# A change to a kernel

A Trainium2 kernel in Tile for eight cores. Each change is traced through the code before it is run; then its result is given, and at the end why.

## The inputs

From the reference program:

~~~python
kernel_name = 'mk_seq_postln_d1_jaxref_r4_5de41b'
~~~

The reference program's inputs, by name, type and shape, before any split over the cores:

~~~text
L0_attn_embedded: bfloat16 [8, 512, 256]
L0_attn_Wq: bfloat16 [256, 256]
L0_attn_bq: bfloat16 [256]
L0_attn_Wk: bfloat16 [256, 256]
L0_attn_bk: bfloat16 [256]
L0_attn_Wv: bfloat16 [256, 256]
L0_attn_bv: bfloat16 [256]
L0_attn_gamma: bfloat16 [256]
L0_attn_beta: bfloat16 [256]
L0_ffn_w1_w: bfloat16 [1024, 256]
L0_ffn_w1_s: bfloat16 [1024]
L0_ffn_w2_w: bfloat16 [1024, 256]
L0_ffn_w2_s: bfloat16 [1024]
L0_ffn_h1_w: bfloat16 [1024, 1024]
L0_ffn_h1_s: bfloat16 [1024]
L0_ffn_h2_w: bfloat16 [1024, 1024]
L0_ffn_h2_s: bfloat16 [1024]
L0_ffn_w3_w: bfloat16 [256, 1024]
L0_ffn_w3_s: bfloat16 [256]
~~~

## The kernel

This version passes the check below.

~~~python
import concourse.bass as bass
from concourse import mybir
from concourse.masks import make_identity
BF = mybir.dt.bfloat16
F32 = mybir.dt.float32
ACT = mybir.ActivationFunctionType
ALU = mybir.AluOpType
AX = mybir.AxisListType
def input_shard_spec():
    return {"L0_attn_embedded": (("core_a", "core_b", "hbm"), None, None)}
def kernel(tc, ins, outs):
    nc = tc.nc
    out = outs[0]
    x_d = ins["L0_attn_embedded"][0]
    SC = 1.0 / float(512.0 ** 0.5)
    EPS = 1e-5
    from contextlib import ExitStack
    with ExitStack() as es:
        cp = es.enter_context(tc.sbuf_pool(name="consts", bufs=1))
        wp = es.enter_context(tc.sbuf_pool(name="weights", bufs=1))
        ap_ = es.enter_context(tc.sbuf_pool(name="acts", bufs=1))
        pp = es.enter_context(tc.sbuf_pool(name="probs", bufs=4))
        tp = es.enter_context(tc.sbuf_pool(name="tmp", bufs=2))
        ps_s = es.enter_context(tc.psum_pool(name="ps_s", bufs=3))
        ps_t = es.enter_context(tc.psum_pool(name="ps_t", bufs=3))
        ps_a = es.enter_context(tc.psum_pool(name="ps_a", bufs=1))
        ps_m = es.enter_context(tc.psum_pool(name="ps_m", bufs=1))
        ET = mybir.EngineType
        es.enter_context(tc.manual_schedule(engines={ET.PE, ET.Activation, ET.DVE, ET.Pool, ET.SP}))
        wz = cp.tile([128, 512], BF, name="wz")
        nc.vector.memset(wz[:], 0.0)
        def warm(n=1):
            wm = ps_m.tile([128, 256], F32, name="mm")
            for _ in range(n):
                nc.tensor.matmul(wm[:], wz[:, 0:128], wz[:, 0:256], start=True, stop=True)
        warm(18)
        wqP = wp.tile([128, 2, 16, 32], BF, name="wqP")
        wkP = wp.tile([128, 2, 16, 32], BF, name="wkP")
        nc.gpsimd.memset(wqP[:], 0.0)
        nc.vector.memset(wkP[:], 0.0)
        def wload(name, d, rows, cols):
            t = wp.tile([128, cols // 128, rows], BF, name=name)
            nc.sync.dma_start_transpose(out=t[:], in_=d)
            return t
        xT = wload("xT", x_d, 512, 256)
        wqT = wload("wqT", ins["L0_attn_Wq"][:, :], 256, 256)
        wkT = wload("wkT", ins["L0_attn_Wk"][:, :], 256, 256)
        wvT = wload("wvT", ins["L0_attn_Wv"][:, :], 256, 256)
        w1T = wload("w1T", ins["L0_ffn_w1_w"][:, :], 1024, 256)
        w2T = wload("w2T", ins["L0_ffn_w2_w"][:, :], 1024, 256)
        h1T = wload("h1T", ins["L0_ffn_h1_w"][:, :], 1024, 1024)
        h2T = wload("h2T", ins["L0_ffn_h2_w"][:, :], 1024, 1024)
        w3T = wload("w3T", ins["L0_ffn_w3_w"][:, :], 256, 1024)
        brow = cp.tile([1, 2, 16, 32], BF, name="brow")
        nc.vector.memset(brow[:], 0.0)
        nc.vector.memset(brow[:, 1, :, 16:17], 1.0)
        nc.scalar.dma_start(out=brow[:, 0, :, 0:16], in_=ins["L0_attn_bq"][:].rearrange("(o h d) -> o h d", o=1, d=16))
        nc.scalar.dma_start(out=brow[:, 1, :, 0:16], in_=ins["L0_attn_bk"][:].rearrange("(o h d) -> o h d", o=1, d=16))
        bvb = cp.tile([128, 256], BF, name="bvb")
        nc.scalar.dma_start(out=bvb[:], in_=ins["L0_attn_bv"][:].partition_broadcast(128))
        x_sb = ap_.tile([128, 4, 256], BF, name="x_sb")
        scr = cp.tile([16, 128], BF, name="scr")
        s1r = cp.tile([128, 1024], BF, name="s1r")
        s2r = cp.tile([128, 1024], BF, name="s2r")
        gam = cp.tile([128, 256], BF, name="gam")
        bet = cp.tile([128, 256], BF, name="bet")
        w3s = cp.tile([128, 256], BF, name="w3s")
        ident = cp.tile([128, 128], BF, name="ident")
        make_identity(nc, ident[:])
        one1 = cp.tile([1, 1], BF, name="one1")
        nc.vector.memset(one1[:], 1.0)
        mps = [cp.tile([128, 4, 32], BF, name="mpad%d" % i) for i in range(4)]
        for m_ in mps:
            nc.vector.memset(m_[:], 0.0)
        vone = cp.tile([128, 32], BF, name="vone")
        nc.vector.memset(vone[:], 0.0)
        nc.vector.memset(vone[:, 16:17], 1.0)
        mhalf = cp.tile([128, 1], F32, name="mhalf")
        nc.vector.memset(mhalf[:], -0.5)
        def padw(P_, T_, eng):
            o, i = P_[:, :, :, 0:16], T_[:].rearrange("p a (h d) -> p a h d", d=16)
            if eng is nc.scalar:
                eng.copy(o, i)
            else:
                eng.tensor_copy(o, i)
        bps = ps_m.tile([128, 8], F32, name="mm")
        for j in range(2):
            for g in range(4):
                nc.tensor.matmul(bps[:, 4 * j + g:4 * j + g + 1],
                                 brow[:, j, 4 * g:4 * g + 4, :].rearrange("p h d -> p (h d)"), one1[:],
                                 start=True, stop=True)
        bcol = cp.tile([128, 8], F32, name="bcol")
        nc.vector.tensor_copy(bcol[:], bps[:])
        scol = cp.tile([128, 16], F32, name="scol")
        def mk_scol():
            sps = ps_m.tile([128, 16], BF, name="mm")
            nc.tensor.transpose(sps[:], scr[:], ident[0:16, 0:16])
            nc.vector.tensor_copy(scol[:], sps[:])
        qT = ap_.tile([128, 4, 512], BF, name="qT")
        kT = ap_.tile([128, 4, 512], BF, name="kT")
        qA = ap_.tile([128, 4, 512], BF, name="qA")
        vF = ap_.tile([128, 4, 16, 32], BF, name="vF")
        vZ = ap_.tile([128, 4, 16, 32], BF, name="vZ")
        nc.gpsimd.memset(vF[:], 0.0)
        nc.gpsimd.memset(vF[:, :, :, 16:17], 1.0)
        nc.gpsimd.memset(vZ[:], 0.0)
        nc.gpsimd.dma_start(out=x_sb[:], in_=x_d.rearrange("(t p) c -> p t c", p=128))
        nc.gpsimd.dma_start(out=s1r[:], in_=ins["L0_ffn_w1_s"][:].partition_broadcast(128))
        nc.gpsimd.dma_start(out=s2r[:], in_=ins["L0_ffn_w2_s"][:].partition_broadcast(128))
        for i, n in enumerate(["h1_s", "h2_s"]):
            nc.gpsimd.dma_start(out=scr[8 * i:8 * i + 8, :], in_=ins["L0_ffn_" + n][:].rearrange("(a b) -> a b", b=128))
        nc.gpsimd.dma_start(out=gam[:], in_=ins["L0_attn_gamma"][:].partition_broadcast(128))
        nc.gpsimd.dma_start(out=bet[:], in_=ins["L0_attn_beta"][:].partition_broadcast(128))
        nc.gpsimd.dma_start(out=w3s[:], in_=ins["L0_ffn_w3_s"][:].partition_broadcast(128))
        def proj_qk(dst, wP, j, g, pool, nm, eng):
            p = pool.tile([128, 512], F32, name=nm)
            for a in range(2):
                nc.tensor.matmul(p[:], wP[:, a, 4 * g:4 * g + 4, :].rearrange("p h d -> p (h d)"), xT[:, a, :],
                                 start=(a == 0), stop=(a == 1))
            bias = bcol[:, 4 * j + g:4 * j + g + 1]
            if eng is nc.scalar:
                nc.scalar.activation(dst[:, g, :], p[:], ACT.Identity, bias=bias)
            else:
                nc.vector.tensor_scalar(out=dst[:, g, :], in0=p[:], scalar1=bias, scalar2=None, op0=ALU.add)
        def proj_half(dst, wP, j, g, f):
            c = slice(256 * f, 256 * f + 256)
            p = ps_t.tile([128, 256], F32, name="st")
            for a in range(2):
                nc.tensor.matmul(p[:], wP[:, a, 4 * g:4 * g + 4, :].rearrange("p h d -> p (h d)"), xT[:, a, c],
                                 start=(a == 0), stop=(a == 1))
            nc.scalar.activation(dst[:, g, c], p[:], ACT.Identity, bias=bcol[:, 4 * j + g:4 * j + g + 1])
        def proj_v(kt):
            p = ps_t.tile([128, 256], F32, name="st")
            for a in range(2):
                nc.tensor.matmul(p[:], xT[:, a, kt * 128:(kt + 1) * 128], wvT[:, a, :], start=(a == 0), stop=(a == 1))
            vr = tp.tile([128, 256], BF, name="vr")
            nc.scalar.copy(vr[:], p[:])
            h = lambda t: t.rearrange("p (h d) -> p h d", d=16)
            nc.gpsimd.tensor_tensor(out=vZ[:, kt, :, 0:16], in0=h(vr[:]), in1=h(bvb[:]), op=ALU.add)
            nc.gpsimd.tensor_copy(vF[:, kt, :, 0:16], vZ[:, kt, :, 0:16])
        def s_head(u, hh):
            g, qt = divmod(u, 4)
            r = slice(32 * hh, 32 * hh + 32)
            s = ps_s.tile([128, 512], F32, name="s")
            nc.tensor.matmul(s[:], qT[r, g, qt * 128:(qt + 1) * 128], kT[r, g, :], start=True, stop=True)
            nc.vector.tensor_reduce(out=mps[u % 4][:, hh, 16:17], in_=s[:], axis=AX.X, op=ALU.max, negate=True)
        def q_part(u):
            g, qt = divmod(u, 4)
            c = slice(qt * 128, qt * 128 + 128)
            p = ps_m.tile([128, 128], F32, name="mm")
            nc.tensor.matmul(p[:], mps[u % 4][:].rearrange("p h d -> p (h d)"), ident[:], start=True, stop=False)
            nc.tensor.matmul(p[:], ident[:], qT[:, g, c], start=False, stop=True)
            nc.scalar.copy(qA[:, g, c], p[:])
        avs = [None] * 4
        Ps = {}
        def t_head(u, hh):
            g, qt = divmod(u, 4)
            c = slice(qt * 128, qt * 128 + 128)
            if hh == 0:
                Ps[u] = pp.tile([128, 4, 4, 128], BF, name="P")
            r = slice(32 * hh, 32 * hh + 32)
            st = ps_t.tile([128, 4, 128], F32, name="st")
            for kt in range(4):
                nc.tensor.matmul(st[:, kt, :], kT[r, g, kt * 128:(kt + 1) * 128], qA[r, g, c], start=True, stop=True)
            nc.scalar.activation(Ps[u][:, hh], st[:], ACT.Exp, scale=SC)
        def quad(si, u, hs):
            tiles = []
            for i in si:
                uu, hh = divmod(i, 4)
                g, qt = divmod(uu, 4)
                r = slice(32 * hh, 32 * hh + 32)
                s_ = ps_s.tile([128, 512], F32, name="s")
                nc.tensor.matmul(s_[:], qT[r, g, qt * 128:(qt + 1) * 128], kT[r, g, :], start=True, stop=True)
                tiles.append((uu, hh, s_))
            if hs:
                g, qt = divmod(u, 4)
                c = slice(qt * 128, qt * 128 + 128)
                if hs[0] == 0:
                    Ps[u] = pp.tile([128, 4, 4, 128], BF, name="P")
                late = not si and hs[0] == 2
                sts = [(ps_s if late else ps_t).tile([128, 4, 128], F32, name="s" if late else "st") for _ in hs]
                for kt in range(4):
                    for hh, st in zip(hs, sts):
                        r = slice(32 * hh, 32 * hh + 32)
                        nc.tensor.matmul(st[:, kt, :], kT[r, g, kt * 128:(kt + 1) * 128], qA[r, g, c], start=True, stop=True)
                for hh, st in zip(hs, sts):
                    nc.scalar.activation(Ps[u][:, hh], st[:], ACT.Exp, scale=SC)
            for uu, hh, s_ in tiles:
                nc.vector.tensor_reduce(out=mps[uu % 4][:, hh, 16:17], in_=s_[:], axis=AX.X, op=ALU.max, negate=True)
        Pms = {}
        def mask(u):
            g, qt = divmod(u, 4)
            Pms[u] = pp.tile([128, 4, 128], BF, name="Pm")
            nc.gpsimd.affine_select(out=Pms[u][:], in_=Ps[u][:, :, qt, :], pattern=[[0, 4], [-1, 128]],
                                    compare_op=ALU.is_ge, fill=0.0, base=0, channel_multiplier=1)
        def av_part(u):
            g, qt = divmod(u, 4)
            if qt == 0:
                avs[g] = ps_a.tile([128, 512], F32, name="av")
            av = avs[g]
            c = slice(qt * 128, qt * 128 + 128)
            P, Pm = Ps.pop(u), Pms.pop(u)
            mms = [(kt, "F" if kt > qt else "1", False) for kt in range(4)] + [(qt, "Z", True)]
            for n, (kt, w, masked) in enumerate(mms):
                for hh in range(4):
                    r = slice(32 * hh, 32 * hh + 32)
                    W = vone[:] if w == "1" else (vF if w == "F" else vZ)[:, kt, 4 * g + hh, :]
                    nc.tensor.matmul(av[r, c], W, Pm[:, hh, :] if masked else P[:, hh, kt, :],
                                     start=(n == 0), stop=(n == 4), skip_group_check=True)
        x1 = ap_.tile([128, 4, 256], BF, name="x1")
        x1T = ap_.tile([128, 2, 512], BF, name="x1T")
        xb = ap_.tile([128, 4, 256], F32, name="xb")
        def stats(src):
            st6 = tp.tile([128, 6], F32, name="st6")
            mv = tp.tile([128, 2], F32, name="mv")
            rs = tp.tile([128, 1], F32, name="rs")
            nc.vector.bn_stats(st6[:], src)
            nc.vector.bn_aggr(mv[:], st6[:])
            nc.vector.tensor_scalar(out=rs[:], in0=mv[:, 1:2], scalar1=EPS, scalar2=None, op0=ALU.add)
            nc.gpsimd.tensor_tensor(out=rs[:], in0=rs[:], in1=mhalf[:], op=ALU.pow)
            return mv, rs
        def z_steps(g):
            fast = g > 0
            T = {}
            def tr():
                T["zt"] = tp.tile([128, 16, 32], F32, name="zt")
                nc.vector.transpose(out=T["zt"][:], in_=avs[g][:].rearrange("p (t j) -> p j t", j=16))
            def rec():
                T["rd"] = tp.tile([128, 16, 1], F32, name="rd")
                nc.vector.reciprocal(T["rd"][:], T["zt"][:, :, 16:17])
            eng = nc.vector if fast else nc.gpsimd
            def mul():
                T["y"] = tp.tile([128, 16, 16], F32, name="y")
                eng.tensor_tensor(out=T["y"][:], in0=T["zt"][:, :, 0:16], in1=T["rd"][:].to_broadcast([128, 16, 16]), op=ALU.mult)
                T["yf"] = T["y"][:].rearrange("p j d -> p (j d)")
            def add():
                eng.tensor_tensor(out=T["yf"], in0=T["yf"], in1=x_sb[:, g, :], op=ALU.add)
            def mkstats(key, nm):
                def bn():
                    T["st6"] = tp.tile([128, 6], F32, name="st6")
                    nc.vector.bn_stats(T["st6"][:], T[key])
                def agg():
                    T["mv"] = tp.tile([128, 2], F32, name="mv")
                    nc.vector.bn_aggr(T["mv"][:], T["st6"][:])
                def rs():
                    T["rs"] = tp.tile([128, 1], F32, name="rs")
                    nc.vector.tensor_scalar(out=T["rs"][:], in0=T["mv"][:, 1:2], scalar1=EPS, scalar2=None, op0=ALU.add)
                    nc.gpsimd.tensor_tensor(out=T["rs"][:], in0=T["rs"][:], in1=mhalf[:], op=ALU.pow)
                def nmr():
                    T["nm"] = tp.tile([128, 1], F32, name="nm")
                    nc.vector.scalar_tensor_tensor(out=T["nm"][:], in0=T["mv"][:, 0:1], scalar=-1.0, in1=T["rs"][:],
                                                   op0=ALU.mult, op1=ALU.mult)
                return [bn, agg, rs] + ([nmr] if nm else [])
            def yn():
                T["yn"] = tp.tile([128, 256], F32, name="yn")
                T["ynf"] = T["yn"][:]
            def n1f():
                yn()
                nc.vector.scalar_tensor_tensor(out=T["ynf"], in0=T["yf"], scalar=T["mv"][:, 0:1], in1=gam[:],
                                               op0=ALU.subtract, op1=ALU.mult)
            def n2f():
                nc.vector.scalar_tensor_tensor(out=T["ynf"], in0=T["ynf"], scalar=T["rs"][:], in1=xb[:, g, :],
                                               op0=ALU.mult, op1=ALU.add)
            def n3f():
                nc.vector.tensor_scalar(out=x1[:, g, :], in0=T["ynf"], scalar1=T["mv"][:, 0:1], scalar2=T["rs"][:],
                                        op0=ALU.subtract, op1=ALU.mult)
            def n1s():
                yn()
                nc.scalar.activation(T["ynf"], T["yf"], ACT.Identity, bias=T["nm"][:], scale=T["rs"][:])
            def n2s():
                nc.gpsimd.tensor_tensor(out=T["ynf"], in0=T["ynf"], in1=gam[:], op=ALU.mult)
                nc.gpsimd.tensor_tensor(out=T["ynf"], in0=T["ynf"], in1=xb[:, g, :], op=ALU.add)
            def n3s():
                nc.scalar.activation(x1[:, g, :], T["ynf"], ACT.Identity, bias=T["nm"][:], scale=T["rs"][:])
            def pt():
                T["p"] = ps_m.tile([128, 2, 128], BF, name="mm")
                for a in range(2):
                    nc.tensor.transpose(T["p"][:, a, :], x1[:, g, a * 128:(a + 1) * 128], ident[:])
            def cp_():
                nc.scalar.copy(x1T[:, :, g * 128:(g + 1) * 128], T["p"][:])
            def nop():
                pass
            N = [nop]
            if fast:
                return ([tr, rec, mul, add] + mkstats("yf", False) + N + [n1f, n2f] + mkstats("ynf", False) + N * 2
                        + [n3f] + N * 3 + [pt, cp_])
            return ([tr, rec, mul, add] + N * 2 + mkstats("yf", True)[:3] + N + mkstats("yf", True)[3:] + N + [n1s, n2s] + N * 2
                    + mkstats("ynf", True)[:3] + N + mkstats("ynf", True)[3:] + N + [n3s] + N + [pt, cp_])
        hA = ap_.tile([128, 8, 512], BF, name="hA")
        hB = ap_.tile([128, 8, 512], BF, name="hB")
        mine = ap_.tile([128, 4, 256], BF, name="mine")
        w1S = wp.tile([128, 2, 1024], BF, name="w1S")
        w2S = wp.tile([128, 2, 1024], BF, name="w2S")
        def l1(tk, ots, pool, nm):
            w = tk.stop - tk.start
            n = len(ots)
            T = {}
            def mm():
                T["ab"] = pool.tile([128, 2, n, w], F32, name=nm)
                for j, W in enumerate((w1S, w2S)):
                    for i, ot in enumerate(ots):
                        for a in range(2):
                            nc.tensor.matmul(T["ab"][:, j, i, :], W[:, a, ot * 128:ot * 128 + 128], x1T[:, a, tk],
                                             start=(a == 0), stop=(a == 1))
            def act():
                T["t"] = tp.tile([128, n, w], F32, name="si", bufs=3)
                nc.scalar.activation(T["t"][:], T["ab"][:, 0], ACT.Tanh, scale=0.5)
            def dve():
                T["u"] = tp.tile([128, n, w], F32, name="su", bufs=3)
                nc.vector.scalar_tensor_tensor(out=T["u"][:], in0=T["t"][:], scalar=1.0, in1=T["ab"][:, 0],
                                               op0=ALU.add, op1=ALU.mult)
            def pool_():
                nc.vector.scalar_tensor_tensor(out=hA[:, ots[0]:ots[0] + n, tk], in0=T["ab"][:, 1], scalar=0.5, in1=T["u"][:],
                                               op0=ALU.mult, op1=ALU.mult)
            return [mm, act, dve, pool_]
        def l1e(tk, ots, pool, nm):
            n, w = len(ots), tk.stop - tk.start
            T = {}
            def mm():
                T["ab"] = pool.tile([128, 2, n, w], F32, name=nm)
                for j, W in enumerate((w1S, w2S)):
                    for i, ot in enumerate(ots):
                        for a in range(2):
                            nc.tensor.matmul(T["ab"][:, j, i, :], W[:, a, ot * 128:ot * 128 + 128], x1T[:, a, tk],
                                             start=(a == 0), stop=(a == 1))
            def ev():
                T["c"] = tp.tile([128, 2, n, w], BF, name="eab", bufs=2)
                nc.scalar.copy(T["c"][:], T["ab"][:])
            def act():
                T["t"] = tp.tile([128, n, w], BF, name="et", bufs=2)
                nc.scalar.activation(T["t"][:], T["c"][:, 0], ACT.Tanh, scale=0.5)
            def pool_():
                T["u"] = tp.tile([128, n, w], BF, name="eu", bufs=2)
                nc.gpsimd.tensor_scalar(out=T["u"][:], in0=T["t"][:], scalar1=0.5, scalar2=0.5, op0=ALU.mult, op1=ALU.add)
                nc.gpsimd.tensor_tensor(out=T["u"][:], in0=T["u"][:], in1=T["c"][:, 0], op=ALU.mult)
            def dve():
                nc.vector.tensor_tensor(out=hA[:, ots[0]:ots[0] + n, tk], in0=T["c"][:, 1], in1=T["u"][:], op=ALU.mult)
            return [mm, ev, act, pool_, dve]
        def hid(f, src, W, dst, so, o2):
            tk = slice(f * 256, f * 256 + 256)
            p = ps_t.tile([128, 2, 256], F32, name="st")
            for i in range(2):
                ot = 2 * o2 + i
                for k in range(8):
                    nc.tensor.matmul(p[:, i, :], W[:, k, ot * 128:ot * 128 + 128], src[:, k, tk], start=(k == 0), stop=(k == 7))
            for i in range(2):
                ot = 2 * o2 + i
                nc.scalar.activation(dst[:, ot, tk], p[:, i, :], ACT.Gelu, scale=scol[:, so + ot:so + ot + 1])
        hP = ap_.tile([128, 8, 256], BF, name="hP")
        def hid_pre(g, q):
            p = ps_t.tile([128, 2, 128], F32, name="st")
            for i in range(2):
                for k in range(8):
                    nc.tensor.matmul(p[:, i, :], h1T[:, k, (2 * q + i) * 128:(2 * q + i) * 128 + 128],
                                     hA[:, k, 128 * g:128 * g + 128], start=(k == 0), stop=(k == 7))
            nc.vector.tensor_copy(hP[:, 2 * q:2 * q + 2, 128 * g:128 * g + 128], p[:])
        def hid_g(g, q, pool, nm):
            tk = slice(128 * g, 128 * g + 128)
            p = pool.tile([128, 2, 128], F32, name=nm)
            for i in range(2):
                for k in range(8):
                    nc.tensor.matmul(p[:, i, :], h2T[:, k, (2 * q + i) * 128:(2 * q + i) * 128 + 128],
                                     hB[:, k, tk], start=(k == 0), stop=(k == 7))
            for i in range(2):
                ot = 2 * q + i
                nc.scalar.activation(hA[:, ot, tk], p[:, i, :], ACT.Gelu, scale=scol[:, 8 + ot:9 + ot])
        def gelu_pre(q):
            for ot in (2 * q, 2 * q + 1):
                nc.scalar.activation(hB[:, ot, 0:256], hP[:, ot, :], ACT.Gelu, scale=scol[:, ot:ot + 1])
        w3S = wp.tile([128, 8, 256], BF, name="w3S")
        def w3_mm(o, g, ks):
            if ks[0] == 0:
                nc.tensor.matmul(o[:], ident[:], x1[:, g, :], start=True, stop=False)
            for k in ks:
                nc.tensor.matmul(o[:], hA[:, k, g * 128:g * 128 + 128], w3S[:, k, :], start=False, stop=(k == 7))
        def w3_fin(os_, gs):
            st6 = [tp.tile([128, 6], F32, name="st6") for _ in gs]
            mv = [tp.tile([128, 2], F32, name="mv") for _ in gs]
            rs = [tp.tile([128, 1], F32, name="rs") for _ in gs]
            R = range(len(gs))
            for i in R:
                nc.vector.bn_stats(st6[i][:], os_[i][:])
            for i in R:
                nc.vector.bn_aggr(mv[i][:], st6[i][:])
            for i in R:
                nc.vector.tensor_scalar(out=rs[i][:], in0=mv[i][:, 1:2], scalar1=EPS, scalar2=None, op0=ALU.add)
            for i in R:
                nc.gpsimd.tensor_tensor(out=rs[i][:], in0=rs[i][:], in1=mhalf[:], op=ALU.pow)
            for i in R:
                nc.vector.tensor_scalar(out=mine[:, gs[i], :], in0=os_[i][:], scalar1=mv[i][:, 0:1], scalar2=rs[i][:],
                                        op0=ALU.subtract, op1=ALU.mult)
        every = ap_.tile([128, 8, 4, 256], BF, name="every")
        def send(g0, n):
            dst = every[:, :, g0:g0 + n, :]
            with tc.collective(replica_groups=[list(range(8))], shared_outs=[dst], sems=1) as cc:
                (recv,) = cc.sems
                cc.remote_dma_broadcast_einops(dst.rearrange("p r t c -> p r (t c)"),
                                               mine[:, g0:g0 + n, :].rearrange("p t c -> p (t c)"),
                                               remote_sem=recv, repeat="R p f -> S p R f")
                cc.wait_inc(recv, 16, acquire=[dst])
            for g in range(g0, g0 + n):
                nc.sync.dma_start(out=out[:, 128 * g:128 * g + 128, :].rearrange("r p c -> p r c"), in_=every[:, :, g, :])
        padw(wqP, wqT, nc.vector)
        padw(wkP, wkT, nc.vector)
        proj_qk(qT, wqP, 0, 0, ps_s, "s", nc.scalar)
        p0 = ps_t.tile([128, 512], F32, name="st")
        for a in range(2):
            nc.tensor.matmul(p0[:], wkP[:, a, 0:4, :].rearrange("p h d -> p (h d)"), xT[:, a, :], start=(a == 0), stop=(a == 1))
        nc.vector.tensor_scalar(out=kT[:, 0, 0:256], in0=p0[:, 0:256], scalar1=bcol[:, 4:5], scalar2=None, op0=ALU.add)
        nc.scalar.activation(kT[:, 0, 256:512], p0[:, 256:512], ACT.Identity, bias=bcol[:, 4:5])
        for hh in range(4):
            s_head(0, hh)
        proj_v(0)
        for hh in range(4):
            s_head(1, hh)
            if hh == 1:
                q_part(0)
                proj_v(1)
        s_head(2, 0)
        s_head(2, 1)
        later = [[] for _ in range(64 + 40)]
        for i, kt in ((0, 2), (2, 3)):
            later[i].append(lambda kt=kt: proj_v(kt))
        for i, g, d in ((1, 1, 1), (10, 2, 3), (24, 3, 3)):
            for n in range(4):
                dst, wP, j, f = (kT, wkP, 1, n) if n < 2 else (qT, wqP, 0, n - 2)
                later[i + d * n].append(lambda dst=dst, wP=wP, j=j, g=g, f=f: proj_half(dst, wP, j, g, f))
        later[22].append(mk_scol)
        for q in range(16):
            j, a, hf = q // 8, (q // 4) % 2, q % 4
            later[8 + 2 * q].append(lambda j=j, a=a, c=slice(256 * hf, 256 * hf + 256): nc.gpsimd.tensor_tensor(
                out=(w1S, w2S)[j][:, a, c], in0=(w1T, w2T)[j][:, a, c], in1=(s1r, s2r)[j][:, c], op=ALU.mult))
        for g in range(4):
            later[12 * g].append(lambda g=g: nc.gpsimd.tensor_tensor(
                out=xb[:, g, :], in0=x_sb[:, g, :], in1=bet[:], op=ALU.add))
        def fold3(k):
            nc.gpsimd.tensor_tensor(out=w3S[:, k, :], in0=w3T[:, k, :], in1=w3s[:], op=ALU.mult)
        E0, H0, E1 = (44, 46, 48, 50), (56, 58, 60, 62), (57, 59, 61, 63)
        zend = []
        for g in range(4):
            base = 16 * g + 18
            st = z_steps(g)
            while (base + len(st) - 2) % 4 != 2:
                st.insert(-2, lambda: None)
            for i, f in enumerate(st):
                later[base + i].append(f)
            zend.append(base + i)
        for p, s0 in enumerate(E0):
            for d, f in zip((0, 0, 1, 2, 4), l1e(slice(0, 128), [2 * p, 2 * p + 1], ps_s, "s")):
                later[s0 + d].append(f)
        for p, s0 in enumerate(H0):
            later[s0].append(lambda p=p: hid_pre(0, p))
        for p, s0 in enumerate(E1):
            for i, f in enumerate(l1(slice(128, 256), [2 * p, 2 * p + 1], ps_s, "s")):
                later[s0].append(f)
        last = 72
        assert len(later) > max(zend)
        WARM = (0, 0)
        for u in range(18):
            for d in range(2):
                i0 = 4 * u + 2 * d + 10
                if WARM[0] <= u < WARM[1]:
                    warm(2)
                quad([i for i in (i0, i0 + 1) if i < 64], u, [2 * d, 2 * d + 1] if u < 16 else [])
                if d == 0 and u + 1 < 16:
                    q_part(u + 1)
                if d == 1 and u < 16:
                    mask(u)
                if d == 1 and 1 <= u <= 16:
                    av_part(u - 1)
                for f in later[4 * u + 2 * d] + later[4 * u + 2 * d + 1]:
                    f()
        for l in later[72:last]:
            for f in l:
                f()
        fl = [f for l in later[max(last, 72):] for f in l]
        def nxt(n):
            for _ in range(n):
                if fl:
                    fl.pop(0)()
        def l1g(g, p, pool=ps_s, nm="s"):
            for f in l1(slice(128 * g, 128 * g + 128), [2 * p, 2 * p + 1], pool, nm):
                f()
        for q in range(4):
            hid_pre(1, q)
            gelu_pre(q)
            nxt((4, 3, len(fl) - 2, 0)[q])
        for p in range(4):
            l1g(2, p, *((ps_s, "s") if p < 3 else (ps_t, "st")))
        nxt(99)
        for k in range(8):
            fold3(k)
        for o2 in range(4):
            hid(0, hB, h2T, hA, 8, o2)
            l1g(3, o2)
        def w3_all(g):
            o = ps_s.tile([128, 256], F32, name="s")
            w3_mm(o, g, range(8))
            w3_fin([o], [g])
            send(g, 1)
        w3_all(0)
        for o2 in range(4):
            hid(1, hA, h1T, hB, 0, o2)
        w3_all(1)
        for q in range(4):
            hid_g(2, q, ps_t, "st")
        hid_g(3, 0, ps_t, "st")
        w3_all(2)
        for q in range(1, 4):
            hid_g(3, q, ps_t, "st")
        w3_all(3)
~~~

## The check

Each version is built for the chip and then run in the instruction-level simulator with its race detector on. The run must end, and the outputs must be finite and agree with the reference within bounds. A version can fail by a data race, a semaphore race, a deadlock, NaN or inf, wrong values, a read of memory that it has not written, or a refusal by the build. The simulator fills memory that was never written with NaN and refuses most reads of bytes that still belong to an earlier tile. Tile gives a tile its slot at its first write; tiles of one tag take their slots in the order in which the code first writes them, while other ready work may be reordered; a deadlock over slots is found when the kernel is built. The race detector takes semaphore waits and drains, with what follows from them, as order. Queue order serves between TensorE's matmuls and transposes, except in the row-tile case below; on another engine it does not order a compute instruction's write after an earlier compute instruction's read, whatever the distance. It also counts as data races, when nothing orders them, two engines on one PSUM bank and 32-partition quadrant, reads included; two matmuls from different row tiles of one tiling mode into one bank and quadrant; and two Pool instructions in which different Q7 cores both read or both write the same 16 partitions, the cores being counted from each operand's start partition. A wait on an engine's compute instruction covers its earlier compute instructions. Most reads of SBUF or PSUM bytes last written under another tensor's name are refused, padding included.

## Change 1, to the kernel above

~~~diff
--- before.py
+++ after.py
@@ -435,7 +435,7 @@
                 out=xb[:, g, :], in0=x_sb[:, g, :], in1=bet[:], op=ALU.add))
         def fold3(k):
             nc.gpsimd.tensor_tensor(out=w3S[:, k, :], in0=w3T[:, k, :], in1=w3s[:], op=ALU.mult)
-        E0, H0, E1 = (44, 46, 48, 50), (56, 58, 60, 62), (57, 59, 61, 63)
+        E0, H0, E1 = (44, 45, 46, 48), (59, 61, 62, 63), (54, 56, 57, 58)
         zend = []
         for g in range(4):
             base = 16 * g + 18
~~~

### Trace

1. There is one hunk. It alters the start slots of three lists of deferred work. E0 (`l1e`, tokens 0:128) goes from 44, 46, 48, 50 to 44, 45, 46, 48. H0 (`hid_pre(0, p)`) goes from 56, 58, 60, 62 to 59, 61, 62, 63. E1 (`l1`, tokens 128:256) goes from 57, 59, 61, 63 to 54, 56, 57, 58. Touched: reads of `x1T`, `hA` and `hP`; tags `s` and `st` (3 banks each), `eab`, `et`, `eu` (2 slots each), `si`, `su` (3 each). No shape changes.

2. E0 against its producer. For g=0, `base` is 18 and the slow list has 26 entries. 18+24=42 and 42%4 is 2, so nothing is inserted. `pt` sits at 42 and `cp_` at 43. The first E0 matmuls at 44 follow `cp_`, so `x1T[:, :, 0:128]` is written before they read it.

3. Does the tighter E0 spacing starve `eab`, with `bufs=2`? With `zip((0, 0, 1, 2, 4), ...)`, `ev` is at 44, 45, 46, 48 and `dve` at 48, 49, 50, 52. The third `ev` (46) needs the first `eab`, whose last reader is `dve` of p=0 at 48. ScalarE therefore stops at 46 until VectorE reaches 48.
   - VectorE first has the `rs` step of z(1) at 46 and the reduces of heads 58 and 59.
   - Those heads need `s` banks. In the order 54, 55, p0, p1, 56, 57, p2, 58, 59 with three banks, heads 58 and 59 take the banks of 56 and 57, which VectorE itself frees.
   - `pool_` of p=0 at 46 needs the Tanh at 45, which is ahead of the stopped `ev`. `mask(11)` needs Exps that are also ahead of it.
   
   No path leads back to the stopped `ev`.

4. The fourth `ev` at 48 waits for `dve` of p=1 at 49, in the same iteration, which needs `pool_` at 47. `et` is freed by `pool_` two pairs back (46 before the Tanh at 47). `eu` of p=0 is freed at 48, where p=0's `dve` is listed before p=2's `pool_`. No cycle appears here either.

5. H0: `hid_pre(0, p)` reads `hA[:, k, 0:128]` for all eight k. The last write is p=3's `dve` at 48+4=52, and the first read is at 59. Each `st` bank is emptied by `nc.vector.tensor_copy(hP[...])`. The pair at 62 and 63 takes two of three banks. `gelu_pre(0)` reads `hP` after the loop. H0 holds.

6. E1 against its producer. For g=1, `base` is 16+18=34. The fast list is 4 steps, 3 statistics, 1 nop, `n1f`, `n2f`, 3 statistics, 2 nops, `n3f`, 3 nops, `pt`, `cp_`: 21 entries. `while (base + len(st) - 2) % 4 != 2` finds 34+19=53, remainder 1, and inserts one entry. Now 34+20=54, remainder 2. So `pt` is at 54 and `cp_` at 55. The old first E1 slot, 57, was after 55; the new one, 54, is before it.

7. Does one slot group's internal order rescue it? Slot 54 is u=13, d=1, run by `for f in later[4 * u + 2 * d] + later[4 * u + 2 * d + 1]`. `later[54]` holds `pt` (appended in the z loop) and then all four `l1` functions of p=0. `later[55]` holds `cp_` and comes after. So `mm` with `x1T[:, a, tk]`, tk=128:256, is traced before `nc.scalar.copy(x1T[:, :, g * 128:(g + 1) * 128], ...)` for g=1.

8. Did anything else write those bytes? `x1T` comes from `ap_` with `bufs=1`, and its only writer is `cp_`. Only columns 0:128 were written, at slot 43. Dependencies follow the code's order, so `cp_` becomes a write after the read and is made to wait for the matmuls; it cannot supply them. PE and ScalarE are both in `manual_schedule`, and no reordering turns a later write into an earlier one.

9. Consequence: the moving operand of those matmuls is never-written SBUF. Its NaN fill would pass through Tanh into `hA[:, 0:2, 128:256]`, then `hid_pre(1, q)` and the output. The other E1 starts, 56, 57 and 58, follow `cp_` and are sound; each frees its `s` bank and its `si` and `su` in the same call.

10. Weighing: the `eab` wait closes without a cycle, and the order between the matmul and `cp_` leaves no race. The read at slot 54 is certain on every schedule and is met before any NaN reaches an output. The forecast is a read of unwritten memory, with NaN as the nearest alternative name for the same fault.

Verdict before the run: it reads memory that it has not written, or goes out of bounds (chance of passing: 3 in 100).

### Result

The version read memory that it had not written, or went out of bounds.

~~~text
concourse.bass_interp.WorkerFailure: Worker process crashed during simulation: 1 (exit code 1), 2 (exit code 1), 3 (exit code 1), 4 (exit code 1), 5 (exit code 1), 6 (exit code 1), 7 (exit code 1), 8 (exit code 1)
Worker 1 raised RuntimeError: Attempt to read data for sbuf tensor x1T_229 (id: 43) accessed memory that's uninitialized
(The other workers' errors are in this exception's `raised`, and on stderr.)
~~~

## Trying a fix

Steps 7 to 9 found this fault: the refused read of `x1T_229` is the slot-54 `mm` of E1 ahead of `cp_` in `later[55]`. A repair must put that start behind `cp_`; 55 is the earliest such slot, and the other new starts stay.

~~~diff
--- before.py
+++ after.py
@@ -436,5 +436,5 @@
         def fold3(k):
             nc.gpsimd.tensor_tensor(out=w3S[:, k, :], in0=w3T[:, k, :], in1=w3s[:], op=ALU.mult)
-        E0, H0, E1 = (44, 45, 46, 48), (59, 61, 62, 63), (54, 56, 57, 58)
+        E0, H0, E1 = (44, 45, 46, 48), (59, 61, 62, 63), (55, 56, 57, 58)
         zend = []
         for g in range(4):
~~~

The z loop fills `later[55]` before the E1 loop does, so `cp_` for g=1 is traced before the four `l1` functions, and columns 128:256 are written before they are read. The two late `s` tiles of that half are emptied by Exps already in order, and `l1` frees its own bank. The remaining risk is the `eab` wait of the tighter E0; its chain runs only to earlier work, so passing is likely. Chance of passing: 92 in 100.

The patched version passed the check.

The run confirms that the read of unwritten `x1T` is gone and that no second fault lay behind it; the patched version was not run on a chip. The words above that the chain of the `eab` wait runs only to earlier work are not right: the third `ev`, at 46, waits for `dve` of p=0 at 48, and the fourth, at 48, for `dve` of p=1 at 49, and both are traced after the `ev` that waits. There is no cycle because neither `dve` needs ScalarE work that stands behind the stopped `ev`, as steps 3 and 4 found. The patch cures the fault: the reader now follows its producer. It gives up one slot of the first E1 start, 55 for 54, which is still two before the old 57. The other new starts of E0, H0 and E1 stay, and passed together with it.

## Why change 1 failed

A dependency follows the order in which the code writes the two accesses: a copy written after a read can only wait for it and cannot feed it. Here that order comes from the deferred lists, and within one list from the order of the appends. Before the change E1 began two slots after the copy, which protected the read.

By the code a chip would be harmed too: the matmuls would take whatever bytes lay in that SBUF region, giving wrong `hA[:, 0:2, 128:256]` (not run).

The trace in hindsight. Step 6 decided it, with steps 7 and 8 closing the two escapes, order within the group and another writer. The patched version keeps `E0 = (44, 45, 46, 48)`, so its pass bears out the outcome of steps 3 and 4: the tight `eab`, `et` and `eu` slots deadlock neither at the build nor in the simulator. The NaN path of step 9 was not run, since the read was refused first.

To carry over. When a deferred reader is moved to an earlier slot, compute the slot of the producing step, padding entries included, for each token group it reads. Check that the producer's slot comes first or, in the same slot, that the producer is appended first.
